# A change to a kernel

A Trainium2 kernel in Tile. Each change is traced through the code before it is run; then its result is given, and at the end why.

## The kernel

This version passes the check below. Parts that the changes do not touch are left out, as marked.

~~~python
import math
from contextlib import ExitStack
import concourse.bass as bass
import concourse.tile as tile
from concourse import mybir
from concourse.bass import ts
from concourse.masks import make_identity
from concourse._compat import with_exitstack
FP = mybir.dt.float32
I32 = mybir.dt.int32
AF = mybir.ActivationFunctionType
ALU = mybir.AluOpType
AX = mybir.AxisListType
PSUM = bass.MemoryType.PSUM
P = 128
EPS = 1e-5
L2_EPS = 1e-12
HEADS = 16
# ... lines 19 to 37 left out
):
    nc = tc.nc
    B, N, D = x.shape
    DC = D // P
    T = B * N
    NT = T // P
# ... lines 44 to 46 left out
    QB = 512
    QT = QB // P
    NBLK = T // QB
    NJ = N // P
    PAIR = 2
    E = router.shape[1]
    I2 = w1.shape[2]
    I = I2 // 2
    FC = E * I // P
    IR = I - P
    TOP = 2
    SETS = ((0, (NBLK - 1) * QT), ((NBLK - 1) * QT, NT))
    FULL = -((E * (P - 1) - TOP * SETS[0][1] * P) // P)
    ONES = TOP * SETS[0][1] + E
    ALL = (TOP * NT * P + E * (P - 1)) // P
    PARTS = 3
    xt = x.rearrange("b (t p) d -> p (b t) d", p=P)
    ot = out.rearrange("b (t p) d -> p (b t) d", p=P)
    const = ctx.enter_context(tc.tile_pool(name="const", bufs=1))
    keep = ctx.enter_context(tc.tile_pool(name="keep", bufs=1))
    xs = keep.tile([P, NT, D], FP, name="xs")
    WEIGHT, TO, BATCH, ROW = D, D + 1, D + 2, D + 4
    rows = keep.tile([P, NT, ROW], FP, name="rows")
    hT = rows[:, :, :D].rearrange("p t (c q) -> p t c q", q=P)
    chosen = keep.tile([P, NT, TOP, E], FP, name="chosen")
    share = keep.tile([P, NT], FP, name="share")
    place = keep.tile([P, NT, TOP], FP, name="place")
    place_i = keep.tile([P, NT, TOP], I32, name="place_i")
    second_to = keep.tile([P, NT], I32, name="second_to")
    at_w1 = keep.tile([P, ALL], I32, name="at_w1")
    at_w2 = keep.tile([P, ALL], I32, name="at_w2")
    wkv_sb = const.tile([P, DC, 2 * DH], FP, name="wkv_sb")
    wq_sb = const.tile([P, DC, HID], FP, tag="wq", name="wq_sb")
    wout_sb = const.tile([P, HEADS, D], FP, name="wout_sb")
    rt_sb = const.tile([P, DC, E], FP, name="rt_sb")
    cT_sb = const.tile([P, DC, B], FP, name="cT_sb")
    gn_col = const.tile([P, DC], FP, name="gn_col")
# ... lines 84 to 88 left out
    for t in range(QT):
        nc.sync.dma_start(out=xs[:, t, :], in_=xt[:, t, :])
# ... lines 91 to 93 left out
    for t in range(QT, TPB):
        nc.sync.dma_start(out=xs[:, t, :], in_=xt[:, t, :])
    nc.sync.dma_start(out=wq_sb[:, :, QB:], in_=wq_in[:, :, QB:])
    nc.sync.dma_start(out=wmod_sb[:, :, 2 * D :], in_=wmod_in[:, :, 2 * D :])
    nc.sync.dma_start(out=xs[:, TPB:, :], in_=xt[:, TPB:, :])
    nc.sync.dma_start(out=wout_sb, in_=wout.rearrange("(h p) n -> p h n", p=P))
    nc.sync.dma_start(out=rt_sb, in_=router.rearrange("(c p) e -> p c e", p=P))
    ident = const.tile([P, P], FP, name="ident")
    make_identity(nc, ident)
    ones = const.tile([P, P], FP, name="ones")
    nc.vector.memset(ones, 1.0)
    before = const.tile([P, P], FP, name="before")
    nc.gpsimd.affine_select(
# ... lines 107 to 117 stand in the diff
    gb = const.tile([P, B, D], FP, name="gb")
    one_cb = const.tile([P, D], FP, name="one_cb")
    sb = const.tile([P, D], FP, name="sb")
    latest = {}
    def rsqrt(out, src, scale, add):
        nc.gpsimd.tensor_scalar(out, src, scale, add, ALU.mult, ALU.add)
        latest["pool"] = nc.gpsimd.tensor_tensor(
            out, out, minus_half[:, : out.shape[1]], ALU.pow
        ).ins
    def statistics(pool, rows, n, name):
        mv = pool.tile([P, QT, 2], FP, tag="mv", name=f"mv_{name}")[:, :n, :]
        for i, row in enumerate(rows):
            st = pool.tile([P, 6], FP, tag="st", name=f"st_{name}_{i}")
# ... lines 131 to 135 left out
    dram = ctx.enter_context(tc.tile_pool(name="dram", bufs=1, space=bass.MemoryType.DRAM))
    sorted_x = dram.tile([ALL * P, ROW], FP, name="sorted_x")
    results = dram.tile([(TOP * NT + ALL) * P, D], FP, name="results")
    class Scattered:
        def __init__(self, name):
            self.name, self.all = name, []
        def alone(self, ins, reason, keep=()):
            tc.declare_no_dep(ins, group=self.name, keep=keep, reason=reason)
            tc.add_to_no_dep_group(self.name, ins)
        def add(self, ins):
            self.alone(ins.ins, "each writes rows of its own")
            self.all.append(ins.ins)
        def read(self, ins, n):
            assert n <= len(self.all)
            self.alone(ins.ins, "the others write other rows", self.all[:n])
            for s in self.all[:n]:
                tc.add_manual_dep(
                    ins.ins,
                    s.name,
                    mybir.DependencyInfo(mybir.DependencyClass.Sync, mybir.DependencyReason.DATA),
                    reason="reads what they wrote",
# ... lines 157 to 163 stand in the diff
        work = attn.enter_context(tc.tile_pool(name="work", bufs=2))
        small = attn.enter_context(tc.tile_pool(name="small", bufs=4))
        ps_s = attn.enter_context(tc.tile_pool(name="ps_s", bufs=3, space=PSUM))
        ps_o = attn.enter_context(tc.tile_pool(name="ps_o", bufs=2, space=PSUM))
        ps_m = attn.enter_context(tc.tile_pool(name="ps_m", bufs=3, space=PSUM))
        gout_bc = work.tile([P, QT, D], FP, tag="proj", name="gout_bc", bufs=1)[:, 0, :]
        nc.sync.dma_start(out=gout_bc, in_=g_out.partition_broadcast(P))
        sc = small.tile([P, DC, B], FP, tag="sc", name="sc", bufs=1)
        nc.scalar.activation(sc, cT_sb, AF.Silu)
        scb = work.tile([P, DC, B, P], FP, tag="scb", name="scb", bufs=1)
        nc.vector.tensor_copy(scb, sc.unsqueeze(3).to_broadcast([P, DC, B, P]))
        def mod_row(b, lo, n, name):
            ps = ps_m.tile([P, 2 * D], FP, tag="mm", name=f"{name}_{b}")
            for c in range(DC):
                nc.tensor.matmul(
                    ps[:, :n],
# ... lines 180 to 184 left out
            return ps
        def modulate_in(b):
            ps = mod_row(b, 0, 2 * D, "s_c")
            nc.vector.tensor_scalar(one_ca[:, b, :], ps[:, D:], 1.0, None, ALU.add)
            nc.scalar.copy(sa[:, b, :], ps[:, :D])
        def gate(dst, b, lo, name):
            ps = mod_row(b, lo, D, name)
            g = work.tile([P, D], FP, tag="h", name=f"g_{name}{b}")
            nc.vector.tensor_copy(g, ps[:, :D])
            mag = work.tile([P, D], FP, tag="z", name=f"mag_{name}{b}")
            nc.vector.scalar_tensor_tensor(mag, g, -1.0, g, ALU.mult, ALU.max)
            nc.vector.tensor_scalar(mag, mag, 0.25, None, ALU.max)
            nc.vector.tensor_scalar(g, g, 0.0, 2.0, ALU.is_ge, ALU.mult)
            nc.vector.scalar_tensor_tensor(dst, g, -1.0, mag, ALU.add, ALU.mult)
        def gate_a(b):
            gate(gg[:, b, :], b, 2 * D, "ga")
            nc.vector.tensor_tensor(gg[:, b, :], gg[:, b, :], gout_bc, ALU.mult)
        def gate_b(b):
            gate(gb[:, b, :], b, 5 * D, "gb")
        def modulate_moe(b):
            ps = mod_row(b, 3 * D, 2 * D, "s_b")
            nc.vector.tensor_scalar(one_cb, ps[:, D:], 1.0, None, ALU.add)
            nc.scalar.copy(sb, ps[:, :D])
        def tables():
# ... lines 209 to 214 stand in the diff
                nc.vector.tensor_copy(rows[:, :, TO].bitcast(I32), second_to)
                nc.vector.tensor_scalar(second_to, second_to, 1, None, ALU.add)
                for b in range(B):
                    nc.vector.memset(rows[:, b * TPB : (b + 1) * TPB, BATCH:], float(b))
        def clear_sorted():
            zero = work.tile([P, ROW], FP, tag="h", name="zero")
            nc.vector.memset(zero, 0.0)
            by_tile = sorted_x.rearrange("(m p) d -> p m d", p=P)
            nc.sync.dma_start(out=by_tile, in_=zero.unsqueeze(1).to_broadcast([P, ALL, ROW]))
            nobody = work.tile([P, ALL, 1], I32, tag="z", name="nobody")
            nc.gpsimd.iota(nobody, [[P, ALL]], base=TOP * NT * P, channel_multiplier=1)
            with nc.allow_non_contiguous_dma(reason="one number of each row"):
                nc.sync.dma_start(out=by_tile[:, :, TO : TO + 1].bitcast(I32), in_=nobody)
        w1_at = []
        def load_w1():
            w1_sb = keep.tile([P, E, DC, I2], FP, tag="w1", name="w1_sb")
# ... lines 231 to 233 left out
            w1_at.append(w1_sb)
        def load_w2():
            w2s = const.tile([P, E, 2, D], FP, tag="wq", name="w2s")
# ... lines 237 to 240 left out
            w1_at.append(w2s)
        kT = big.tile([P, T], FP, name="kT")
        vs = big.tile([P, NT, DH], FP, name="vs")
        def normalised(src, n, scale, name):
            return scaled(src, n, lengths(src, n, scale, name), name)
        def lengths(src, n, scale, name):
            sq = work.tile([P, n, DH], FP, tag="sq", name=f"sq_{name}", bufs=1)
            rn = small.tile([P, n], FP, tag="rn", name=f"rn_{name}")
            nc.scalar.activation(sq, src, AF.Square)
            nc.vector.tensor_reduce(rn, sq, AX.X, ALU.add)
            rsqrt(rn, rn, 1.0 / ROOT_SCALE**2, L2_EPS / (scale * ROOT_SCALE) ** 2)
            return rn
        def scaled(src, n, rn, name):
            vn = work.tile([P, n, DH], FP, tag=f"vn{n}", name=f"vn_{name}")
            latest["multiplied"] = nc.vector.tensor_tensor(
                vn, src, rn.unsqueeze(2).to_broadcast([P, n, DH]), ALU.mult
            ).ins
            return vn
        z_of, kn_of = {}, {}
        def norm_in(t, h, mv, rs, i):
            b = t // TPB
            nc.vector.scalar_tensor_tensor(
                h, xs[:, t, :], mv[:, i, 0:1], one_ca[:, b, :], ALU.subtract, ALU.mult
            )
            nc.vector.scalar_tensor_tensor(
                h, h, rs[:, i : i + 1], sa[:, b, :], ALU.mult, ALU.add
            )
        def norm_again(t, h, mv, rs, i):
            z = work.tile([P, D], FP, tag="z", name=f"z_{t}")
            nc.vector.tensor_scalar(
                z, h, mv[:, i, 0:1], rs[:, i : i + 1], ALU.subtract, ALU.mult
            )
            z_of[t] = z
        def transposed(t, both):
            z = z_of.pop(t)
# ... lines 276 to 278 left out
            for c in range(DC):
                if both and c:
                    nc.vector.tensor_scalar(
                        hT[:, t, c, :], tp[:, c, :], gn_col[:, c : c + 1], None, ALU.mult
# ... lines 283 to 300 left out
        def key_lengths(tiles, kvs):
            rn = small.tile([P, QT], FP, tag="rn", name=f"rnk_{tiles[0]}")[:, : len(tiles)]
            for i, kv in enumerate(kvs):
                sq = work.tile([P, HG, DH], FP, tag="sq", name=f"sqk_{tiles[i]}", bufs=1)
# ... lines 305 to 307 left out
        def normalised_keys(tiles, kvs, rn):
            for i, kv in enumerate(kvs):
                kn = work.tile([P, DH], FP, tag="vn1", name=f"vnk_{tiles[i]}")
                nc.vector.tensor_scalar(kn, kv[:, 0, :], rn[:, i : i + 1], None, ALU.mult)
                kn_of[tiles[i]] = kn
        def prep_norm(t):
            mv, rs = statistics(small, [xs[:, t, :]], 1, f"p{t}")
# ... lines 315 to 323 left out
        def prep_key(t):
            kp = ps_m.tile([P, P], FP, tag="mm", name=f"kp_{t}")
            nc.tensor.transpose(kp, kn_of.pop(t), ident)
            nc.scalar.copy(kT[:, ts(t, P)], kp)
        HG = QB // DH
        NG = HEADS // HG
        CW = P // HG
        class Queries:
# ... lines 332 to 336 left out
            def make(self, pool=ps_m, tag="mm"):
                g, i = self.units.pop(0)
# ... lines 339 to 348 left out
            def turn(self, only_act=False):
                g, i, qn = self.made.pop(0)
                tp = ps_m.tile([P, HG, P], FP, tag="mm", name=f"qp_{self.blk}_{i}_{g}")
                for j in range(HG):
                    nc.tensor.transpose(tp[:, j, :], qn[:, j, :], ident)
                if i == 0:
                    self.group(g)
                dst = self.groups[g][:, :, ts(i, P)]
                if i % 2 and not only_act:
                    nc.vector.tensor_copy(dst, tp)
                else:
                    nc.scalar.copy(dst, tp)
# ... lines 361 to 366 left out
        def attention(blk, q, steps, besides):
            b = blk * QB // N
            sums, outs, probs = {}, {}, {}
# ... lines 370 to 378 left out
            def gather(h, j):
                p = probs.pop((h, j))
                if j == 0:
                    outs[h] = ps_o.tile([P, QB], FP, tag="o", name=f"o_{blk}_{h}")
                    sums[h] = work.tile(
# ... lines 384 to 389 left out
                if j:
                    first = probs.pop(h) if j == 1 else sums[h]
# ... lines 392 to 394 left out
            def close(h0):
# ... lines 396 to 408 left out
                for i in range(HG):
                    wide = work.tile(
                        [P, QB], FP, tag="wide", name=f"wide_{blk}_{h0 + i}", bufs=HG
                    )
                    nc.sync.dma_start(out=wide, in_=spread[i, :].partition_broadcast(P))
                    nc.vector.tensor_tensor(
                        q.head(h0 + i), q.head(h0 + i), wide, ALU.mult
# ... lines 416 to 419 left out
            for n, (h, j) in enumerate(steps):
                for f in besides.pop(n, ()):
# ... lines 422 to 427 left out
            assert not besides
            return lambda: close(HEADS - HG)
        def project(blk, q, last, o, between):
            def done(i, g):
                for f in between.get((i, g), ()):
                    f()
            def heads(ps, i, lo, hi):
                for h in range(lo, hi):
                    nc.tensor.matmul(
                        ps,
# ... lines 438 to 442 left out
            first = HEADS - HG
            ps = [ps_m.tile([P, D], FP, tag="mm", name=f"pr_{blk}_{i}") for i in range(2)]
            heads(ps[0], 0, 0, 3)
            last()
            heads(ps[0], 0, 3, first)
            heads(ps[1], 1, 0, first)
            for i in range(2):
                heads(ps[i], i, first, HEADS)
                nc.scalar.copy(o[:, i, :], ps[i])
                done(i, NG - 1)
            for i in range(2, QT):
                ps = ps_m.tile([P, D], FP, tag="mm", name=f"pr_{blk}_{i}")
                for g in range(NG):
                    heads(ps, i, g * HG, (g + 1) * HG)
                    if g == NG - 1:
                        nc.scalar.copy(o[:, i, :], ps)
                    done(i, g)
        class Settle:
            def __init__(self, blk):
                self.blk = blk
                self.o = work.tile([P, QT, D], FP, tag="proj", name=f"proj_{blk}", bufs=1)
                self.of_o, self.of_x, self.rT = [None] * QT, [None] * QT, [None] * QT
                self.ls = keep.tile([P, QT, E], FP, tag="ls", name=f"ls_{blk}")
# ... lines 466 to 468 left out
            def moments(self, rows, i0, name):
                n = len(rows)
                mv, rs = statistics(self.small, rows, n, f"{name}{self.blk}_{i0}")
# ... lines 472 to 474 left out
            def residual(self, i0, i1):
                blk, o = self.blk, self.o
                b = blk * QB // N
                t0 = blk * QT
                for i in range(i0, i1):
                    nc.vector.tensor_scalar(
                        o[:, i, :], o[:, i, :], *self.of_o[i], ALU.subtract, ALU.mult
                    )
                    nc.vector.tensor_tensor(o[:, i, :], o[:, i, :], gg[:, b, :], ALU.mult)
                at = xs[:, t0 + i0 : t0 + i1, :]
                nc.vector.tensor_tensor(at, at, o[:, i0:i1, :], ALU.add)
            def norms(self, i0, i1):
                t0 = self.blk * QT
                self.of_x[i0:i1] = self.moments([xs[:, t0 + i, :] for i in range(i0, i1)], i0, "x")
# ... lines 489 to 492 left out
            def turn(self, i):
                t = self.blk * QT + i
                row = rows[:, t, :D]
                mean, rs = self.of_x[i]
                nc.vector.scalar_tensor_tensor(
                    row, xs[:, t, :], mean, one_cb, ALU.subtract, ALU.mult
                )
                nc.vector.scalar_tensor_tensor(row, row, rs, sb, ALU.mult, ALU.add)
                tp = self.psum.tile([P, DC, P], FP, tag=self.tag, name=f"tp2_{t}")
                for c in range(DC):
                    nc.tensor.transpose(tp[:, c, :], row[:, ts(c, P)], ident)
                self.rT[i] = self.wide.tile([P, DC, P], FP, tag="h", name=f"rT_{t}")
                nc.scalar.copy(self.rT[i], tp)
            def logits(self, i):
                rT = self.rT[i]
                lg = self.psum.tile([P, E], FP, tag=self.tag, name=f"lg_{self.blk}_{i}")
                for c in range(DC):
                    nc.tensor.matmul(
                        lg, rT[:, c, :], rt_sb[:, c, :], start=(c == 0), stop=(c == DC - 1)
                    )
                nc.vector.tensor_copy(self.ls[:, i, :], lg)
            def weights(self):
                blk, ls = self.blk, self.ls
                t0 = blk * QT
                def wide(a):
                    return a.unsqueeze(2).to_broadcast([P, QT, E])
                def largest(k):
                    m = self.small.tile([P, QT], FP, tag="m", name=f"m_{blk}_{k}")
                    at = chosen[:, t0 : t0 + QT, k, :]
                    nc.vector.tensor_reduce(m, ls, AX.X, ALU.max)
                    nc.vector.tensor_tensor(at, ls, wide(m), ALU.is_equal)
                    nc.vector.tensor_tensor(
                        at, at, rank.unsqueeze(1).to_broadcast([P, QT, E]), ALU.mult
                    )
                    r = self.small.tile([P, QT], FP, tag="r", name=f"r_{blk}_{k}")
                    nc.vector.tensor_reduce(r, at, AX.X, ALU.max)
                    nc.vector.tensor_tensor(at, at, wide(r), ALU.is_equal)
                    return m, at
# ... lines 531 to 536 stand in the diff
                nc.vector.tensor_scalar(p1, e2, 1.0, None, ALU.add)
                nc.vector.reciprocal(p1, p1)
                nc.vector.tensor_tensor(e2, e2, p1, ALU.mult)
        filled = keep.tile([P, E], FP, name="filled")
        nc.vector.memset(filled, 0.0)
        full = keep.tile([P, E], FP, name="full")
        end = keep.tile([P, PARTS, E], FP, name="end")
        limit = keep.tile([P, E], FP, name="limit")
        below = keep.tile([P, E], FP, name="below")
        above = keep.tile([P, E], FP, name="above")
        def count(blk, work, psum, tag):
            t0 = blk * QT
            n = QT * TOP
            pairs = chosen[:, t0 : t0 + QT].rearrange("p t k e -> p (t k) e")
            ps = psum.tile([P, 2, n, E], FP, tag=tag, name=f"count_{blk}")
            for i, m in enumerate((before, ones)):
                nc.tensor.matmul(
                    ps[:, i].rearrange("p n e -> p (n e)"),
                    m,
                    pairs.rearrange("p n e -> p (n e)"),
# ... lines 557 to 586 stand in the diff
            pairs = chosen[:, t0:t1].rearrange("p t k e -> p (t k) e")
            number = place[:, t0:t1].rearrange("p t k -> p (t k)")
            def of_expert(table, name):
                each = work.tile([P, n, E], FP, tag="h", name=f"each_{name}_{i}")
                nc.vector.tensor_tensor(
                    each, pairs, table.unsqueeze(1).to_broadcast([P, n, E]), ALU.mult
                )
                out = work.tile([P, n], FP, tag="z", name=f"{name}_{i}")
                nc.vector.tensor_reduce(out, each, AX.X, ALU.add)
# ... lines 596 to 608 stand in the diff
            nc.vector.tensor_tensor(
                past,
                counts[:, m0:m1].unsqueeze(2).to_broadcast([P, n, k]),
                end[:, :parts].rearrange("p a e -> p (a e)").unsqueeze(1).to_broadcast([P, n, k]),
                ALU.is_ge,
            )
            owner = work.tile([P, n], FP, tag="z", name=f"owner_{m0}")
            nc.vector.tensor_reduce(owner, past, AX.X, ALU.add)
            nc.vector.tensor_scalar(owner, owner, float(k - 1), None, ALU.min)
            part = work.tile([P, n], FP, tag="h", name=f"part_{m0}")
            for a in range(1, parts):
                nc.vector.tensor_scalar(
                    part, owner, float(E), -float(E), ALU.is_ge, ALU.mult
                )
# ... lines 623 to 633 stand in the diff
            nc.vector.tensor_tensor(
                end[:, 1], end[:, 1], end[:, 0, E - 1 : E].to_broadcast([P, E]), ALU.add
            )
            nc.vector.tensor_scalar(limit, full, float(P), None, ALU.mult)
            nc.vector.tensor_tensor(below, end[:, 0], full, ALU.subtract)
# ... lines 639 to 665 stand in the diff
                out_offset=bass.IndirectOffsetOnAxis(ap=to, axis=0),
                in_=rows[:, t, :],
                in_offset=None,
            )
            into_x.add(ins)
        def scatter_some(k, t, n):
            to = work.tile([P, HG, DH], I32, tag="sq", name=f"to_{k}_{t}", bufs=1)[:, 0, :n]
            nc.vector.tensor_copy(to, place_i[:, t : t + n, k])
            for i in range(n):
                scatter(to[:, i : i + 1], t + i)
        def choose_second(t0, t1):
            nc.gpsimd.tensor_copy(rows[:, t0:t1, WEIGHT], share[:, t0:t1])
            nc.gpsimd.tensor_copy(rows[:, t0:t1, TO].bitcast(I32), second_to[:, t0:t1])
        def warm(n, name):
            ps = ps_m.tile([P, QB], FP, tag="mm", name=f"warm_{name}")
            for _ in range(n):
                nc.tensor.matmul(
                    ps.rearrange("p (a b) -> p a b", b=P),
                    ones,
                    ones.unsqueeze(1).to_broadcast([P, QB // P, P]),
# ... lines 686 to 690 left out
        def some_queries(tiles, h0):
            u = ps_s.tile([P, PAIR, PAIR, DH], FP, tag="s", name=f"q_{tiles[0]}_{h0}")
            for i, t in enumerate(tiles):
                for c in range(DC):
                    nc.tensor.matmul(
                        u[:, i].rearrange("p h d -> p (h d)"),
                        hT[:, t, c, :],
                        wq_sb[:, c, h0 * DH : (h0 + PAIR) * DH],
# ... lines 699 to 702 left out
        def turn_some(tiles, h0, vn):
            tp = ps_m.tile([P, PAIR, PAIR, P], FP, tag="mm", name=f"qp_{tiles[0]}_{h0}")
            for h in range(PAIR):
                for i in range(PAIR):
                    nc.tensor.transpose(tp[:, h, i, :], vn[:, i * PAIR + h, :], ident)
            dst = q.groups[0][:, h0 : h0 + PAIR, tiles[0] * P : (tiles[0] + PAIR) * P]
            nc.scalar.copy(dst.rearrange("p h (i k) -> p h i k", k=P), tp)
        low, high = [list(range(t, t + PAIR)) for t in range(0, QT, PAIR)]
        def first_norm(tiles, mv, rs):
            both = work.tile([P, QB], FP, tag="p", name=f"h_{tiles[0]}", bufs=4)
            hs = [both[:, ts(i, D)] for i in range(PAIR)]
            for i, t in enumerate(tiles):
                norm_in(t, hs[i], mv, rs, i)
            return hs
        def second_norm(tiles, hs, mv, rs):
            for i, t in enumerate(tiles):
                norm_again(t, hs[i], mv, rs, i)
        middle, last = [list(range(t, t + PAIR)) for t in range(QT, TPB, PAIR)]
# ... lines 721 to 726 left out
        with tc.manual_schedule(engines=engines):
            warm(3, "a")
            x_low = statistics(small, [xs[:, t, :] for t in low], PAIR, "p_low")
            x_high = statistics(small, [xs[:, t, :] for t in high], PAIR, "p_high")
            modulate_in(0)
            none = small.tile([P, 1], FP, name="none", bufs=1)
            nc.scalar.activation(none, ones[:, 0:1], AF.Exp)
            warm(7, "b")
            h_low = first_norm(low, *x_low)
            n_low = statistics(small, h_low, PAIR, "n_low")
            h_high = first_norm(high, *x_high)
            second_norm(low, h_low, *n_low)
            n_high = statistics(small, h_high, PAIR, "n_high")
# ... lines 740 to 746 left out
            x_mid = statistics(small, [xs[:, t, :] for t in middle], PAIR, "p_mid")
# ... lines 748 to 759 left out
            both = work.tile([P, QB], FP, tag="p", name="h_mid", bufs=4)
            h_mid = [both[:, ts(i, D)] for i in range(PAIR)]
# ... lines 762 to 766 left out
            q_more = some_queries(low, PAIR)
            n_mid = statistics(small, h_mid, PAIR, "n_mid")
# ... lines 769 to 777 left out
        def norms_of_last():
            with tc.issue_after(anchor):
                x_last = statistics(small, [xs[:, t, :] for t in last], PAIR, "p_last")
                h_last = []
                for i, t in enumerate(last):
                    h = work.tile([P, D], FP, tag="h", name=f"h_{t}")
                    norm_in(t, h, *x_last, i)
                    h_last.append(h)
                n_last = statistics(small, h_last, PAIR, "n_last")
                second_norm(last, h_last, *n_last)
        def on_tensor(f, *a):
            with tc.issue_after(latest["tensor"]):
                f(*a)
        def turn_rows(tiles):
            for t in tiles:
                transposed(t, False)
        def keys_of(tiles):
            kvs = [key_value(t, ps_m, "mm") for t in tiles]
            for t, kv in zip(tiles, kvs):
                value(t, kv)
            normalised_keys(tiles, kvs, key_lengths(tiles, kvs))
        def turn_keys(tiles):
            for t in tiles:
                prep_key(t)
        def finish_low():
            turn_some(low, PAIR, normalised(q_more, HG, SCALE, "q_more"))
        def make_rest():
            made["rest"] = normalised(some_queries(high, PAIR), HG, SCALE, "q_rest")
        def turn_rest():
            turn_some(high, PAIR, made["rest"])
        FIRST = ((0, NJ // 2), (NJ // 2, NJ // 2 + PAIR), (NJ // 2 + PAIR, NJ))
        settle = None
        for blk in range(NBLK):
# ... lines 811 to 816 left out
            def at(h, j, f, *a):
                besides[h * NJ + j].append(lambda: f(*a))
            after = Queries(blk + 1) if blk + 1 < NBLK else None
            for h in range(HEADS):
                src = q if h < HEADS - HG else after
                if src is not None:
                    late = (11, 8, 5, 1)[h] if not blk and h < HG else 0
                    at(h, late, src.make)
                    at(h, late + 4, src.turn)
            if settle is not None:
                for i in range(QT):
# ... lines 828 to 833 stand in the diff
                at(0, 0, on_tensor, turn_rows, middle)
                at(0, 1, on_tensor, keys_of, middle)
                at(0, 3, finish_low)
                at(0, 5, on_tensor, turn_keys, middle)
                at(0, 5, on_tensor, turn_rows, last)
                at(0, 6, on_tensor, keys_of, last)
                at(1, 2, on_tensor, turn_keys, last)
# ... lines 841 to 853 left out
            if blk == NBLK - 1:
                at(QT + 2, 2, place_first, work)
                times = [(k, t) for k in range(TOP) for t in range(0, SETS[0][1], 3)]
                for n, (k, t) in enumerate(times):
                    if k and not t:
                        at(QT + 3 + n, 2, choose_second, *SETS[0])
                    at(QT + 3 + n, 3, scatter_some, k, t, 3)
                at(HEADS - HG + 1, 0, load_w2)
            for t in range(TPB, NT):
# ... lines 863 to 868 left out
            settle = Settle(blk)
            between = {}
            if after is None:
                between = {
                    (1, NG - 1): [lambda: settle.all_norms(0, 2)],
                    (2, NG - 1): [lambda: settle.all_norms(2, 3)],
                    (3, 1): [lambda: settle.turn(0)],
                    (3, 2): [lambda: settle.logits(0), lambda: settle.turn(1)],
                    (3, 3): [lambda: settle.logits(1)],
                }
            project(blk, q, last, settle.o, between)
            if after is not None:
                settle.all_norms(0, QT)
            q = after
        w1_sb, w2s = w1_at
    with ExitStack() as moe:
        NEXT = 5
        me = moe.enter_context(tc.tile_pool(name="me", bufs=1))
        mg = moe.enter_context(tc.tile_pool(name="mg", bufs=3))
# ... lines 888 to 894 stand in the diff
        TURNS = 3
        acts = [mg.tile([P, 2 * P], FP, name=f"sact_{i}", bufs=1) for i in range(TURNS)]
        for a in acts:
            nc.gpsimd.memset(a[:, I:], 0.0)
        w1_flat = w1_sb.rearrange("p e c i -> p (e c i)")
        w2_flat = w2s.rearrange("p e c d -> p (e c d)")
        last = (E - 1) * DC * I2
# ... lines 902 to 904 left out
        class Sorted:
            def __init__(self, m):
                self.m = m
                if m < EARLY + NEXT:
                    pool = mx if m < EARLY else me
# ... lines 910 to 913 left out
                into_x.read(load, TOP * (SETS[0][1] if m < FULL else NT))
            def turn(self):
                m = self.m
                tp = ps_t.tile([P, DC, P], FP, tag="t", name=f"xp_{m}")
                for c in range(DC):
                    nc.tensor.transpose(tp[:, c, :], self.x[:, ts(c, P)], ident)
                self.xT = mg.tile([P, DC, P], FP, tag="xT", name=f"xT_{m}")
                nc.scalar.copy(self.xT, tp)
            def up(self):
                m = self.m
                at = nc.values_load(
# ... lines 925 to 928 left out
                    skip_runtime_bounds_check_because="the expert's number is clamped",
# ... lines 930 to 939 left out
                g = mg.tile([P, I], FP, tag="g", name=f"sg_{m}")
                nc.scalar.activation(g, u[:, :I], AF.Silu)
                self.act = acts[m % TURNS]
                nc.vector.tensor_tensor(self.act[:, :I], g, u[:, I:], ALU.mult)
            def turn_back(self):
                m = self.m
                tp = ps_t.tile([P, 2, P], FP, tag="t", name=f"ap_{m}")
                for c in range(2):
                    nc.tensor.transpose(tp[:, c, :], self.act[:, ts(c, P)], ident)
                self.actT = mg.tile([P, 2, P], FP, tag="sactT", name=f"sactT_{m}")
                nc.scalar.copy(self.actT, tp)
            def down(self):
                m = self.m
                at = nc.values_load(
                    at_w2[0:1, m : m + 1],
                    engines=[mybir.EngineType.PE],
                    min_val=0,
                    max_val=(E - 1) * 2 * D,
                    skip_runtime_bounds_check_because="the expert's number is clamped",
                )
                y = ps_y.tile([P, D], FP, tag="y", name=f"sy_{m}")
                for c in range(2):
                    nc.tensor.matmul(
                        y,
                        self.actT[:, c, :],
                        w2_flat[:, c * D :][:, bass.ds(at, D)],
                        start=(c == 0),
                        stop=(c == 1),
                    )
                ysb = mg.tile([P, D], FP, tag="ysb", name=f"ysb_{m}", bufs=5)
                self.evicted = nc.vector.scalar_tensor_tensor(
                    ysb, y, self.x[:, WEIGHT : WEIGHT + 1], self.gate, ALU.mult, ALU.mult
                )
                ins = nc.gpsimd.indirect_dma_start(
                    out=results,
                    out_offset=bass.IndirectOffsetOnAxis(
                        ap=self.x[:, TO : TO + 1].bitcast(I32), axis=0
                    ),
                    in_=ysb,
                    in_offset=None,
                )
                self.scattered = ins.ins
                into_results.add(ins)
            def gates(self):
                if self.m >= ONES:
                    self.gate = gb[:, B - 1, :]
                    return
                self.gate = mg.tile([P, D], FP, tag="gate", name=f"gate_{self.m}")
                nc.vector.scalar_tensor_tensor(
                    self.gate, gb_more, self.x[:, BATCH : BATCH + 1], gb[:, 0, :],
                    ALU.mult, ALU.add,
                )
        def fetch(t):
            y = row_buffer(f"y_{t}").rearrange("p (k d) -> p k d", k=TOP)
            load = nc.sync.dma_start(
                out=y,
                in_=results[TOP * t * P : TOP * (t + 1) * P, :].rearrange(
                    "(p k) d -> p k d", k=TOP
                ),
# ... lines 999 to 1025 stand in the diff
            for f in late.get(m, ()):
                f()
            if m < ALL:
# ... lines 1029 to 1059 stand in the diff
    import concourse.bacc as bacc
    from concourse.bass_utils import run_bass_kernel_spmd
    w2 = np.asarray(inputs["L0_ffn_w2"])
    laid = [
        ("x", inputs["L0_attn_x"]),
        ("g_norm", inputs["L0_attn_g_norm"]),
        ("wq", inputs["L0_attn_Wq"]),
        ("wkv", inputs["L0_attn_Wkv"]),
# ... lines 1068 to 1077 left out
    for name, a in laid:
        a = np.ascontiguousarray(a)
        arrays[f"in_{name}_dram"] = a
        args.append(
# ... lines 1082 to 1086 left out
    args.append(
# ... lines 1088 to 1095 left out
~~~

## The check

Each version is built for the chip and then run in the instruction-level simulator with its race detector on. The run must end, and the outputs must be finite and agree with the reference within bounds. A version can fail by a data race, a semaphore race, a deadlock, NaN or inf, wrong values, a read of memory that it has not written, or a refusal by the build. The simulator fills memory that was never written with NaN and refuses most reads of bytes that still belong to an earlier tile. Tile gives a tile its slot at its first write; tiles of one tag take their slots in the order in which the code first writes them, while other ready work may be reordered; a deadlock over slots is found when the kernel is built. The race detector takes semaphore waits and drains, with what follows from them, as order. Queue order serves between TensorE's matmuls and transposes, except in the row-tile case below; on another engine it does not order a compute instruction's write after an earlier compute instruction's read, whatever the distance. It also counts as data races, when nothing orders them, two engines on one PSUM bank and 32-partition quadrant, reads included; two matmuls from different row tiles of one tiling mode into one bank and quadrant; and two Pool instructions in which different Q7 cores both read or both write the same 16 partitions, the cores being counted from each operand's start partition. A wait on an engine's compute instruction covers its earlier compute instructions. Most reads of SBUF or PSUM bytes last written under another tensor's name are refused, padding included.

## Change 1, to the kernel above

~~~diff
--- before.py
+++ after.py
@@ -107,11 +107,17 @@
         before, ones, [[1, P]], ALU.is_gt, 0.0, base=0, channel_multiplier=-1
     )
     counts = const.tile([P, ALL], FP, name="counts")
+    in_rows = const.tile([P, NT], FP, name="in_rows")
     minus_half = const.tile([P, QT], FP, name="minus_half")
     nc.vector.memset(minus_half, -0.5)
     euler = const.tile([P, QT], FP, name="euler")
     nc.vector.memset(euler, math.e)
     rank = const.tile([P, E], FP, name="rank")
+    upto = const.tile([P, E, E], FP, name="upto")
+    nc.gpsimd.affine_select(
+        upto, ones[:, : E * E].rearrange("p (e f) -> p e f", f=E), [[1, E], [-1, E]], ALU.is_ge, 0.0,
+        base=0, channel_multiplier=0,
+    )
     one_ca = const.tile([P, B, D], FP, name="one_ca")
     sa = const.tile([P, B, D], FP, name="sa")
     gg = const.tile([P, B, D], FP, name="gg")
@@ -157,7 +163,7 @@
                 )
     into_x = Scattered("into_x")
     into_results = Scattered("into_results")
-    EARLY = 3
+    EARLY = 2
     mx = ctx.enter_context(tc.tile_pool(name="mx", bufs=1))
     with ExitStack() as attn:
         big = attn.enter_context(tc.tile_pool(name="big", bufs=1))
@@ -209,6 +215,7 @@
             with tc.issue_after(latest["pool"]), tc.issue_after(latest["vector"]):
                 nc.gpsimd.iota(at_w1, [[1, ALL]], base=0, channel_multiplier=0)
                 nc.vector.tensor_copy(counts, at_w1)
+                nc.vector.tensor_scalar(in_rows, counts[:, :NT], float(P), None, ALU.mult)
                 for e in range(E):
                     nc.vector.memset(rank[:, e : e + 1], float(E - e))
                 nc.gpsimd.iota(second_to, [[TOP * P, NT]], base=0, channel_multiplier=TOP)
@@ -531,6 +538,9 @@
                 m1, at1 = largest(0)
                 nc.vector.scalar_tensor_tensor(ls, at1, FAR, ls, ALU.mult, ALU.add)
                 m2, at2 = largest(1)
+                self.largest = m1, m2
+            def shares(self):
+                t0, (m1, m2) = self.blk * QT, self.largest
                 p1, e2 = rows[:, t0 : t0 + QT, WEIGHT], share[:, t0 : t0 + QT]
                 nc.vector.tensor_tensor(e2, m2, m1, ALU.subtract)
                 nc.gpsimd.tensor_tensor(e2, euler, e2, ALU.pow)
@@ -557,30 +567,37 @@
                     start=True,
                     stop=True,
                 )
+            sums = [
+                work.tile([P, n + 1, E], FP, tag="runs", name=f"runs_{blk}_{i}") for i in range(2)
+            ]
+            nc.vector.tensor_copy(sums[0][:, 0], filled)
+            nc.vector.tensor_copy(sums[0][:, 1:], ps[:, 1])
+            by = 1
+            while by <= n:
+                old, new = sums
+                nc.vector.tensor_tensor(new[:, by:], old[:, by:], old[:, : n + 1 - by], ALU.add)
+                nc.vector.tensor_copy(new[:, :by], old[:, :by])
+                sums, by = [new, old], 2 * by
             own = work.tile([P, n, E], FP, tag="z", name=f"own_{blk}")
-            for i in range(n):
-                nc.vector.tensor_tensor(own[:, i], ps[:, 0, i], filled, ALU.add)
-                nc.vector.tensor_tensor(filled, filled, ps[:, 1, i], ALU.add)
+            nc.vector.tensor_tensor(own, ps[:, 0], sums[0][:, :n], ALU.add)
+            nc.vector.tensor_copy(filled, sums[0][:, n])
             nc.vector.tensor_tensor(own, own, pairs, ALU.mult)
             nc.vector.tensor_reduce(
                 place[:, t0 : t0 + QT].rearrange("p t k -> p (t k)"), own, AX.X, ALU.add
             )
         def tiles_of(out, work, op, first, n):
             over = work.tile([P, E, n], FP, tag="z", name=f"over_{first}")
-            nc.vector.tensor_scalar(
-                over, counts[:, first : first + n].unsqueeze(1).to_broadcast([P, E, n]),
-                float(P), None, ALU.mult,
-            )
             nc.vector.tensor_tensor(
-                over, filled.unsqueeze(2).to_broadcast([P, E, n]), over, op
+                over,
+                filled.unsqueeze(2).to_broadcast([P, E, n]),
+                in_rows[:, first : first + n].unsqueeze(1).to_broadcast([P, E, n]),
+                op,
             )
             nc.vector.tensor_reduce(out, over, AX.X, ALU.add)
-        def summed(end, n):
-            nc.vector.tensor_copy(end[:, 0:1], n[:, 0:1])
-            for e in range(1, E):
-                nc.vector.tensor_tensor(
-                    end[:, e : e + 1], end[:, e - 1 : e], n[:, e : e + 1], ALU.add
-                )
+        def summed(end, n, work, name):
+            part = work.tile([P, E, E], FP, tag="z", name=f"part_{name}")
+            nc.vector.tensor_tensor(part, upto, n.unsqueeze(1).to_broadcast([P, E, E]), ALU.mult)
+            nc.vector.tensor_reduce(end, part, AX.X, ALU.add)
         def places(i, work):
             t0, t1 = SETS[i]
             n = (t1 - t0) * TOP
@@ -596,13 +613,13 @@
                 return out
             beyond = of_expert(limit, "limit")
             nc.vector.tensor_tensor(beyond, number, beyond, ALU.is_ge)
+            first = of_expert(below, "below")
+            nc.vector.tensor_tensor(first, first, number, ALU.add)
             more = of_expert(above, "above")
             nc.vector.tensor_tensor(beyond, beyond, more, ALU.mult)
-            nc.vector.tensor_tensor(number, number, beyond, ALU.add)
-            first = of_expert(below, "below")
-            nc.vector.tensor_tensor(
-                place_i[:, t0:t1].rearrange("p t k -> p (t k)"), number, first, ALU.add
-            )
+            return nc.vector.tensor_tensor(
+                place_i[:, t0:t1].rearrange("p t k -> p (t k)"), first, beyond, ALU.add
+            ).ins
         def experts(m0, m1, parts, work, tag):
             n, k = m1 - m0, parts * E
             past = work.tile([P, n, k], FP, tag=tag, name=f"past_{m0}")
@@ -623,11 +640,9 @@
                 nc.vector.tensor_tensor(owner, owner, part, ALU.add)
             nc.vector.tensor_scalar(at_w1[:, m0:m1], owner, float(DC * I2), None, ALU.mult)
             nc.vector.tensor_scalar(at_w2[:, m0:m1], owner, float(2 * D), None, ALU.mult)
-        def in_rows(table):
-            nc.vector.tensor_scalar(table, table, float(P), None, ALU.mult)
         def place_first(work):
             tiles_of(full, work, ALU.is_ge, 1, SETS[0][1])
-            summed(end[:, 0], full)
+            summed(end[:, 0], full, work, "full")
             nc.vector.tensor_scalar(
                 end[:, 1], rank, -1.0, float(E + 1), ALU.mult, ALU.add
             )
@@ -639,27 +654,30 @@
             nc.vector.tensor_scalar(above, end[:, 1], -1.0, None, ALU.add)
             nc.vector.tensor_tensor(above, above, end[:, 0], ALU.subtract)
             for table in (below, above):
-                in_rows(table)
+                nc.vector.tensor_scalar(table, table, float(P), None, ALU.mult)
             places(0, work)
             experts(0, FULL, 1, work, "h")
+        def limits_of_second():
+            nc.vector.tensor_scalar(full, full, 1.0, None, ALU.add)
+            nc.vector.tensor_scalar(limit, full, float(P), None, ALU.mult)
+            nc.vector.tensor_tensor(below, end[:, 1], full, ALU.subtract)
+            nc.vector.tensor_scalar(below, below, float(P), None, ALU.mult)
         def place_second(work):
             more = end[:, 2]
-            tiles_of(limit, work, ALU.is_gt, 0, NT)
-            nc.vector.tensor_scalar(full, full, 1.0, None, ALU.add)
-            nc.vector.tensor_tensor(limit, limit, full, ALU.subtract)
-            nc.vector.tensor_scalar(limit, limit, 0.0, None, ALU.max)
-            summed(more, limit)
+            needs = work.tile([P, E], FP, tag="needs", name="needs")
+            tiles_of(needs, work, ALU.is_gt, 0, NT)
+            nc.vector.tensor_tensor(needs, needs, full, ALU.subtract)
+            nc.vector.tensor_scalar(needs, needs, 0.0, None, ALU.max)
+            summed(more, needs, work, "more")
             nc.vector.tensor_tensor(
                 more, more, end[:, 1, E - 1 : E].to_broadcast([P, E]), ALU.add
             )
-            nc.vector.tensor_tensor(below, end[:, 1], full, ALU.subtract)
-            nc.vector.tensor_tensor(above, more, limit, ALU.subtract)
+            nc.vector.tensor_tensor(above, more, needs, ALU.subtract)
             nc.vector.tensor_tensor(above, above, end[:, 1], ALU.subtract)
-            nc.vector.tensor_scalar(limit, full, float(P), None, ALU.mult)
-            for table in (below, above):
-                in_rows(table)
-            places(1, work)
-            experts(FULL, ALL, PARTS, work, "past")
+            nc.vector.tensor_scalar(above, above, float(P), None, ALU.mult)
+            placed = places(1, work)
+            with tc.issue_after(placed):
+                experts(FULL, ALL, PARTS, work, "past")
         def scatter(to, t):
             ins = nc.gpsimd.indirect_dma_start(
                 out=sorted_x,
@@ -828,6 +846,7 @@
                     at(1 + i, 2, settle.turn, i)
                     at(1 + i, 3, settle.logits, i)
                 at(1 + QT, 2, settle.weights)
+                at(1 + QT, 2, settle.shares)
                 at(1 + QT, 4, count, blk - 1, work, ps_m, "mm")
             if blk == 0:
                 at(0, 0, norms_of_last)
@@ -888,7 +907,6 @@
         ms = moe.enter_context(tc.tile_pool(name="ms", bufs=2))
         RING = 18
         mr = moe.enter_context(tc.tile_pool(name="mr", bufs=RING))
-        my = moe.enter_context(tc.tile_pool(name="my", bufs=4))
         ps_u = moe.enter_context(tc.tile_pool(name="ps_u", bufs=3, space=PSUM))
         ps_t = moe.enter_context(tc.tile_pool(name="ps_t", bufs=3, space=PSUM))
         ps_y = moe.enter_context(tc.tile_pool(name="ps_y", bufs=2, space=PSUM))
@@ -999,27 +1017,30 @@
             )
             into_results.read(load, ONES if t < SETS[0][1] else ALL)
             return y
-        def combine(t, y):
-            res = my.tile([P, D], FP, tag="res", name=f"res_{t}")
-            nc.vector.tensor_tensor(res, y[:, 0, :], y[:, 1, :], ALU.add)
-            nc.vector.tensor_tensor(res, res, xs[:, t, :], ALU.add)
-            nc.sync.dma_start(out=ot[:, t, :], in_=res)
+        def combine(t, y, queue):
+            sum_ = y[:, 0, :]
+            nc.vector.tensor_tensor(sum_, sum_, y[:, 1, :], ALU.add)
+            nc.vector.tensor_tensor(sum_, sum_, xs[:, t, :], ALU.add)
+            queue.dma_start(out=ot[:, t, :], in_=sum_)
         settle.pools(mg, ms, ps_t, "t")
         gb_more = mg.tile([P, D], FP, name="gb_more", bufs=1)
         nc.vector.tensor_tensor(gb_more, gb[:, 1, :], gb[:, 0, :], ALU.subtract)
         tiles = []
         fetched, have = [], 0
-        LAG = 4
+        back = done = 0
         late = {
             0: [lambda: settle.all_norms(QT - 1, QT)],
             1: [lambda: settle.turn(QT - 2)],
             2: [lambda: settle.logits(QT - 2)],
-            5: [lambda: settle.turn(QT - 1)],
-            6: [lambda: settle.logits(QT - 1), settle.weights],
-            8: [lambda: count(NBLK - 1, mg, ps_t, "t"), lambda: place_second(mg)],
+            3: [limits_of_second],
+            4: [lambda: settle.turn(QT - 1)],
+            5: [lambda: settle.logits(QT - 1), settle.weights],
+            6: [settle.shares],
+            7: [lambda: count(NBLK - 1, mg, ps_t, "t"), lambda: place_second(mg)],
         }
-        SCATTERS = 9
-        for m in range(ALL + LAG):
+        SCATTERS = 10
+        LATER = 24
+        for m in range(ALL + 3):
             there = ALL if m >= SCATTERS + TOP else FULL
             while len(tiles) < min(m + 1 + PRE, there):
                 tiles.append(Sorted(len(tiles)))
@@ -1029,31 +1050,31 @@
                 tiles[m].turn()
             if 0 <= m - 1 < ALL:
                 tiles[m - 1].up()
-            if 0 <= m - 3 < ALL:
-                tiles[m - 3].gates()
-                tiles[m - 3].turn_back()
-            if m >= LAG:
-                tiles[m - LAG].down()
+            sooner = m >= LATER
+            while back < min(m - 2 + sooner, ALL):
+                tiles[back].gates()
+                tiles[back].turn_back()
+                back += 1
+            while done < min(m - 3 + sooner, ALL):
+                tiles[done].down()
+                done += 1
             if SCATTERS <= m < SCATTERS + TOP:
                 k = m - SCATTERS
-                with tc.issue_after(tiles[m - LAG].scattered):
+                with tc.issue_after(tiles[done - 1].scattered):
                     if k:
                         choose_second(*SETS[1])
                     for t in range(*SETS[1]):
                         scatter(place_i[:, t, k : k + 1], t)
-            n = (m - (ONES + LAG - 1)) * 2
-            for t in range(have, max(have, min(n, SETS[0][1]))):
-                fetched.append((m, t, fetch(t)))
+            for t in range(have, min(max(have, 2 * (done - ONES)), SETS[0][1])):
+                fetched.append((t, fetch(t)))
                 have = t + 1
-            while fetched and fetched[0][0] <= m - 2:
-                with tc.issue_after(tiles[m - LAG].evicted.ins):
-                    combine(*fetched.pop(0)[1:])
-        assert have == SETS[0][1]
-        for _, t, y in fetched:
-            combine(t, y)
-        fetched = [(t, fetch(t)) for t in range(*SETS[1])]
-        for t, y in fetched:
-            combine(t, y)
+        assert have == SETS[0][1] and done == ALL
+        for i, (t, y) in enumerate(fetched):
+            behind = tiles[min(ALL - 3 + i // 2, ALL - 1)].evicted.ins
+            with tc.issue_after(behind):
+                combine(t, y, nc.sync if i < PAIR * 2 else nc.scalar)
+        for t, y in [(t, fetch(t)) for t in range(*SETS[1])]:
+            combine(t, y, nc.sync)
 _OUT = ((2, 1024, 256), "float32")
 def kernel(**inputs):
     import numpy as np
~~~

### Trace

1. The hunks in order.
 - Consts: `in_rows` [P, NT] and `upto` [P, E, E] join `const`. `upto` is filled by a Pool `affine_select` from `ones`.
 - `EARLY` goes from 3 to 2 (pool `mx`).
 - `tables`: `in_rows` = `counts[:, :NT]` * P.
 - `weights` is split. `shares` takes the second half and `self.largest` carries m1 and m2.
 - `count`: the serial sum becomes a doubling scan over two tiles of a new tag "runs".
 - `tiles_of` reads `in_rows`. `summed` is now a masked product (tag "z") and a reduce.
 - `places`: `first` is computed before `more`, and the final add takes `first` and `beyond` (tags "h" and "z").
 - The function `in_rows` goes. `limits_of_second` is new. `place_second` uses a tile `needs`, and `experts` is issued after `placed`.
 - A call of `settle.shares` is added in the block loop.
 - Pool `my` goes. `combine` adds in place in the fetched buffer and takes a queue.
 - The MoE loop: `late` is re-timed, `SCATTERS = 10`, `LATER = 24`, counters `back` and `done`, and the combines move to the end.

2. Constants. D = 256, B = 2, N = 1024 give T = 2048, NT = 16, NBLK = 4, QT = 4, SETS = ((0,12),(12,16)). E is not printed. The `wq` tag holds DC * HID, and `w2s` in it holds E * 512 floats, so E = 8 fits and is used below. Then FULL = -((1016 - 3072)//128) = 17, ONES = 32, ALL = 5112//128 = 39.

3. `upto`: is the mask the right way round? The pattern `[[1, E], [-1, E]]` with base 0 gives e - f, and `is_ge` keeps 1 where f <= e. `ones[:, : 64]` lies within 128 columns and is set by the memset above. `part` = upto * n[f], reduced over f, gives the inclusive sum that the removed loop gave. Both operands are in SBUF. It closes.

4. `in_rows` values: `counts` holds 0..38, so `in_rows` holds 0..1920. `tiles_of(full, ..., 1, 12)` reads columns 1..12 and `tiles_of(needs, ..., 0, 16)` reads 0..15. The old products were the same. The writer runs in `tables`, right after `counts` is written, and Tile tracks the dependency. It closes.

5. `count` scan, n = 8. s0[0] = `filled` and s0[1:9] = `ps[:, 1]`.
 - by = 1: s1[1:9] = s0[1:9] + s0[0:8], s1[0] = s0[0].
 - by = 2 writes s0 from s1, by = 4 writes s1, by = 8 writes s0[8] = s1[8] + s1[0] and s0[0:8].
 - by = 16 stops. `sums[0]` is the newest, entry i = filled + the first i counts.
 The line `own = ps[:, 0] + sums[0][:, :n]` has one PSUM input, which is what the Trainium skill's PSUM page allows VectorE. Each "runs" tile is written in full before it is read. Two tiles are live in a tag of two slots (`work`) or three (`mg`). It closes.

6. Space. Attention gains in_rows 64 + upto 256 + runs 2 * 288 = 896 bytes, and `EARLY` gives back one row of 260 floats, 1040 bytes. The MoE phase loses `my` (4096 bytes). Nothing is tight from this change.

7. `shares`: m1 and m2 are of tag "m", held in `self.largest` until `shares`, called directly after `weights` in the block loop and one step later at the tail. `weights` writes two of these per block and nothing printed uses that tag between. The slot count of `self.small` at the tail is 2 (`ms`), which holds m1 and m2. It closes on the printed lines.

8. `places`, arithmetic. The old result was number + beyond * above + below. The new one is (below + number) + beyond * above. `number` is no longer altered, and only `place_i` is read by the printed scatters. The values agree.

9. `places`, slots. Every call of `of_expert` makes `out = work.tile([P, n], FP, tag="z", ...)` and writes it with `tensor_reduce`. Does the new order keep more of them alive than there are slots? For `places(0, work)`, called by `at(QT + 2, 2, place_first, work)`, the pool is `tc.tile_pool(name="work", bufs=2)`, and no printed "z" tile passes its own `bufs`. The lifetimes are:
 - `beyond` ("z", first slot): written by the limit reduce, last read by the final add into `place_i`.
 - `first` ("z", second slot): written by the below reduce, last read by the same final add.
 - `more` ("z", a third tile): its first write is the reduce of `above`, after `first`.
 The write of `more` needs a slot that `beyond` or `first` has released. Both are released only after the `first, beyond` add. That add reads `beyond` after `tensor_tensor(beyond, beyond, more, ALU.mult)`, which reads `more`. So `more` waits for the add and the add waits for `more`.

10. Could reordering escape it? Tiles of one tag are first written in code order, so `more` comes third, and swapping other ready work releases neither holder. In the old order `beyond` and `more` were the two live tiles, `beyond` was last used by `number + beyond`, and `first` came after that, so two slots were enough. The cycle is real in the new order. The "h" tiles `each` are dead after their reduce and play no part.

11. Second call: `places(1, mg)` runs in `mg` with bufs=3, so three "z" tiles fit there. Only the first-set call is stuck, and it comes earlier.

12. `limits_of_second` at m = 3: full + 1, limit = full * P, below = (end1 - full) * P, as the old `place_second` computed them. `experts(0, FULL, ...)` does not use `below`. The values hold. `needs` replaces `limit` as scratch, and `above` = (more - needs - end1) * P is as before.

13. MoE loop. At m = 11 `there` = 17, so tile 11 exists. At m = 12 all 32 scatters into `sorted_x` are recorded, before any `read` of 32. `down` runs at m - 4, then at m - 3 from m = 24, where both `while` loops take two trips; `turn_back` precedes `down` within them. At m = 41 `done` reaches 39 and `have` reaches min(14, 12) = 12. The asserts hold. `fetch(t)` first occurs with done = 33, so its `read` of 32 is met.

14. `combine` in place: y is read and written on VectorE, then sent by DMA, with Tile tracking y. Twelve fetched buffers plus the late tiles stay within `RING = 18`, as far as the printed lines show; the ring's own lines are left out.

15. Weighing. The arithmetic, masks, scan, space and loop counters hold. The fault of step 9 holds on every schedule: three "z" tiles are live at once in a pool of two slots, in a cycle through `more`. It should be found when the kernel is built, while slots are given out for `place_first`, before any simulated value exists. The forecast is a deadlock over slots.

Verdict before the run: it deadlocks (chance of passing: 4 in 100).

### Result

The version deadlocked.

~~~text
DeadlockException: Deadlock detected!
Tile w2s_6014 (needed by I-6015, InstMemset from kernel.py::245) is waiting for a slot of tag 'wq' of pool 'const' (bufs=1); all of that tag's slots are held by wq_sb_71.
Tile above_0_5463 (needed by I-5464, InstTensorReduce from kernel.py::612) is waiting for a slot of tag 'z' of pool 'work' (bufs=2); all of that tag's slots are held by below_0_5458, limit_0_5453.
If the tiles on a line above must be live at the same time, raise bufs= for their tag or give some of them another tag.
  line 1113, in kernel: with tile.TileContext(nc) as tc:
~~~

## Trying a fix

Step 9 found this fault. The message's `above_0_5463` is `more`, the third tile of tag 'z' in pool 'work' (bufs=2); `limit_0_5453` and `below_0_5458` are `beyond` and `first`. The `w2s_6014` line, waiting for `wq_sb_71`, is likely a consequence: its release stands behind the stuck work.

~~~diff
--- before.py
+++ after.py
@@ -615,9 +615,9 @@
             nc.vector.tensor_tensor(beyond, number, beyond, ALU.is_ge)
             first = of_expert(below, "below")
-            nc.vector.tensor_tensor(first, first, number, ALU.add)
+            nc.vector.tensor_tensor(number, number, first, ALU.add)
             more = of_expert(above, "above")
             nc.vector.tensor_tensor(beyond, beyond, more, ALU.mult)
             return nc.vector.tensor_tensor(
-                place_i[:, t0:t1].rearrange("p t k -> p (t k)"), first, beyond, ALU.add
+                place_i[:, t0:t1].rearrange("p t k -> p (t k)"), number, beyond, ALU.add
             ).ins
         def experts(m0, m1, parts, work, tag):
~~~

The sum now goes into `number`, so `first` is last read before `more` is written, and two slots of 'z' suffice in the order the change chose. `beyond` has compared `number` before it is altered, and each set has its own columns of `place`, which the old code altered too. No space is added. The remaining risk is a fault hidden behind the deadlock, in the retimed MoE loop or the ring of 18 buffers, whose own lines are left out. Chance of passing: 82 in 100.

The patched version passed the check.

The run confirms that two slots of tag `z` now suffice, and that no second fault of those the check looks for lay behind the deadlock; the patched version was not run on a chip. The patch cures the fault and keeps the early `first`, giving up only that `place` stays unaltered. That `w2s_6014` waited behind the stuck work rests on left-out lines.

## Why change 1 failed

The deciding rule comes from the text of the check: a tile gets its slot at its first write, tiles of one tag are first written in code order, and a slot must be free. In the earlier passing kernel, `number, number, beyond` was the last read of `beyond` and came before the write of `first`, so at most two results of `of_expert` were ever live.

On a chip. The build stops while the instructions are being ordered, so no program exists and nothing reaches a chip.

The trace in hindsight. Steps 9 and 10 decided it, and they hold. Step 11 rightly clears the call in `mg`, where `bufs=3`.

FULL = 17, ONES = 32, ALL = 39 and the growth of 64 + 256 + 576 = 896 bytes rest on E = 8 in step 2, which is inferred from the `wq` tile, since E is not printed. The cycle does not depend on it. Step 7 rests in part on left-out lines, and step 14 on the ring's.

The trace named no second fault. The first result bears on steps 9 and 10. The patched version ran with the scan, the masks and the loop counters of the change in it and passed, though no run tested any of them alone.

To carry over. When a change moves a tile's first write ahead of the last use (read or write) of an earlier tile of the same tag, or moves that use later, list each tile of that tag from first write to last use and compare the most live at once with that pool's `bufs`, or with the tiles' own `bufs` where they pass one, for every pool the function is called with. Where there are more than `bufs`, the build deadlocks if every holder's last use must wait, directly or through other work, for the tile that needs the slot; otherwise that tile only waits.
